# Conditioned masked attention with RMS normalisation and a quaternion output mix

A Trainium2 kernel in Tile, and a series of changes to it. Each change is traced through the code, then its result is given.

For eight batches the kernel computes 16-head attention over the last 128 keys, projects, normalises by RMS, adds the residual and mixes four chunks per output; `wide_path` covers other masks at run time. Weights, inputs and keys are split into high and low float32r parts, and `passes` gives the operands of three summed matmuls for each projection product. `narrow_path` runs steps `g` from -3 to 32, and `spread` sorts the operations of a step by position, so projections, maxima, scores and outputs of different chunks interleave. `tc.manual_schedule` keeps PE in code order, and the Trainium skill's page "TensorE: Matmul & The Clock Gate" states that matmuls start and complete in program order. SBUF tiles share tagged slots from `BUFS`, the eight PSUM banks are shared by five tags, and a slot passes on only after the last access to its tile.

## The inputs

The reference program's inputs, by name, type and shape:

~~~text
x: float32 [8, 512, 512]
cond_256: float32 [8, 128]
mask_SxS_bk1: bool [512, 512]
L0_cond_Wq: float32 [512, 512]
L0_cond_Wk: float32 [512, 512]
L0_cond_Wv: float32 [512, 512]
L0_cond_Wo: float32 [512, 512]
L0_cond_rms_scale: float32 [512]
L0_cond_Wc: float32 [1024, 128]
L0_cond_bc: float32 [1024]
L1_cond_q_right: float32 [4, 128]
L1_cond_spectral_gate: float32 [1, 1, 1, 128]
~~~

## The kernel

This version passes the check below.

~~~python
from contextlib import ExitStack
import concourse.bass as bass
import concourse.tile as tile
from concourse import mybir
from concourse._compat import with_exitstack
F32 = mybir.dt.float32
FR = mybir.dt.float32r
I32 = mybir.dt.int32
U8 = mybir.dt.uint8
AF = mybir.ActivationFunctionType
ALU = mybir.AluOpType
AX = mybir.AxisListType
PSUM = bass.MemoryType.PSUM
DRAM = bass.MemoryType.DRAM
B, S, E, P = 8, 512, 512, 128
H, D = 16, 32
NC = E // P
KL = 128
K0 = S - KL
SCALE = D ** -0.5
NEG = -1.0e30
def f32(ap):
    return ap.bitcast(F32)
def small_constants(nc, new, sb, ps, params, wb, mod, nm):
    cond, rms, wc, bc, qr, gate = params
    condT = sb.tile([P, B], F32, name="condT")
    nc.sync.dma_start(condT, cond)
    wcT = new("qh", "wcT", F32, (P, 2 * E))
    nc.sync.dma_start(wcT, wc)
    bcT = sb.tile([P, 8], F32, name="bcT")
    nc.sync.dma_start(bcT, bc)
    rmsT = sb.tile([P, NC], F32, name="rmsT")
    nc.sync.dma_start(rmsT, rms)
    qrT = sb.tile([P, 4], F32, name="qrT")
    nc.sync.dma_start(qrT, qr)
    gateT = sb.tile([P, 1], F32, name="gateT")
    nc.sync.dma_start(gateT, gate)
    sl = sb.tile([P, B], F32, name="sl")
    nc.scalar.activation(sl, condT, AF.Exp, scale=-1.0)
    nc.vector.tensor_scalar_add(sl, sl, 1.0)
    nc.vector.reciprocal(sl, sl)
    nc.vector.tensor_mul(sl, sl, condT)
    pm = ps.tile([P, 8, B], F32, name="pm", tag="pp")
    for j in range(8):
        nc.tensor.matmul(pm[:, j, :], wcT[:, j * P:(j + 1) * P], sl, start=True, stop=True)
    nc.vector.tensor_tensor(mod, pm, bcT.unsqueeze(2).to_broadcast([P, 8, B]), ALU.add)
    nc.vector.tensor_scalar(wb, mod[:, 4:8, :], -1.0, -1.0, ALU.mult, ALU.add)
    nc.vector.tensor_tensor(wb, wb, rmsT.unsqueeze(2).to_broadcast([P, NC, B]), ALU.mult)
    sq = sb.tile([P, B], F32, name="sqq")
    nn = sb.tile([P, 2], F32, name="nn")
    nc.vector.tensor_mul(sq, condT, condT)
    nc.vector.tensor_reduce(nn[:, 0:1], sq, AX.X, ALU.add)
    sq2 = sb.tile([P, 4], F32, name="sq2")
    nc.vector.tensor_mul(sq2, qrT, qrT)
    nc.vector.tensor_reduce(nn[:, 1:2], sq2, AX.X, ALU.add)
    nc.vector.tensor_scalar_add(nn, nn, 1.0e-8)
    rn = sb.tile([P, 2], F32, name="rn")
    tn = sb.tile([P, 2], F32, name="tn")
    nc.scalar.activation(rn, nn, AF.Ln)
    nc.scalar.activation(rn, rn, AF.Exp, scale=-0.5)
    for _ in range(2):
        nc.vector.tensor_mul(tn, rn, rn)
        nc.vector.tensor_mul(tn, tn, nn)
        nc.vector.tensor_scalar(tn, tn, -0.5, 1.5, ALU.mult, ALU.add)
        nc.vector.tensor_mul(rn, rn, tn)
    ql = sb.tile([P, 2, 4], F32, name="ql4")
    qq = sb.tile([P, 2, 4], F32, name="qr4")
    nc.vector.tensor_scalar(ql[:, 0, :], condT[:, 0:4], rn[:, 0:1], None, ALU.mult)
    nc.vector.tensor_scalar(ql[:, 1, :], ql[:, 0, :], -1.0, None, ALU.mult)
    nc.vector.tensor_scalar(qq[:, 0, :], qrT, rn[:, 1:2], None, ALU.mult)
    nc.vector.tensor_scalar(qq[:, 0, :], qq[:, 0, :], gateT, None, ALU.mult)
    nc.vector.tensor_scalar(qq[:, 1, :], qq[:, 0, :], -1.0, None, ALU.mult)
    left = [[(0, 0), (1, 1), (2, 1), (3, 1)], [(1, 0), (0, 0), (3, 1), (2, 0)],
            [(2, 0), (3, 0), (0, 0), (1, 1)], [(3, 0), (2, 1), (1, 0), (0, 0)]]
    right = [[(0, 0), (1, 0), (2, 0), (3, 0)], [(1, 1), (0, 0), (3, 1), (2, 0)],
             [(2, 1), (3, 0), (0, 0), (1, 1)], [(3, 1), (2, 1), (1, 0), (0, 0)]]
    lm = sb.tile([P, 4, 4], F32, name="lm")
    rm = sb.tile([P, 4, 4], F32, name="rm")
    for i in range(4):
        for j in range(4):
            c, s = left[i][j]
            nc.vector.tensor_copy(lm[:, i, j:j + 1], ql[:, s, c:c + 1])
            c, s = right[i][j]
            nc.vector.tensor_copy(rm[:, i, j:j + 1], qq[:, s, c:c + 1])
    tm = sb.tile([P, 4, 4], F32, name="tm")
    for k in range(4):
        dst = nm if k == 0 else tm
        nc.vector.tensor_tensor(dst, lm[:, :, k:k + 1].to_broadcast([P, 4, 4]),
                                rm[:, k:k + 1, :].to_broadcast([P, 4, 4]), ALU.mult)
        if k:
            nc.vector.tensor_add(nm, nm, tm)
    for i in range(4):
        nc.vector.tensor_scalar_add(nm[:, i, i:i + 1], nm[:, i, i:i + 1], 1.0)
@with_exitstack
def tile_kernel(ctx, tc, xT, xk, cond, mask, wq, wk, wv, wo, rms, wc, bc, qr, gate, cst, hot, yT):
    nc = tc.nc
    nc.scalar.preload_act_table_set("natural_log_exp_and_others")
    cs = ctx.enter_context(tc.tile_pool(name="cs", bufs=1))
    fi = cs.tile([1, 1], I32, name="fi")
    consts = cs.tile([P, 2 * P + 1], F32, name="consts")
    nc.sync.dma_start(consts, cst)
    ident, iota = consts[:, 0:P], consts[:, P:2 * P + 1]
    ones = cs.tile([P, P], F32, name="ones")
    nc.vector.memset(ones, 1.0)
    eps = cs.tile([P, 1], F32, name="eps")
    nc.vector.memset(eps, 1.0e-6)
    wb = cs.tile([P, NC, B], F32, name="wb")
    mod = cs.tile([P, 8, B], F32, name="mod")
    nm = cs.tile([P, 4, 4], F32, name="nm")
    shared = (ident, ones, eps, wb, mod, nm)
    params = (cond, rms, wc, bc, qr, gate)
    narrow_path(tc, xT, xk, mask, wq, wk, wv, wo, iota, hot, params, yT, shared, fi)
    wide = nc.values_load(fi[0:1, 0:1], min_val=0, max_val=1 << 26)
    with tc.If(wide > 0):
        wide_path(tc, xT, mask, wq, wk, wv, wo, yT, shared)
def read_mask(nc, new, sb, ps, mask, iota, ident, ones, fi, sel, deadb):
    m0 = new("mt", "m0", U8)
    mc = sb.tile([P, 1], U8, name="mc")
    nc.sync.dma_start(m0[:, K0:S], mask[0:1, K0:S].to_broadcast([P, KL]))
    nc.sync.dma_start(mc, mask[0:1, K0:S].rearrange("o t -> t o"))
    m0f = new("nw2", "m0f")
    nc.vector.tensor_copy(deadb, m0[:, K0:S])
    livec = sb.tile([P, 1], F32, name="livec")
    nc.vector.tensor_copy(livec, mc)
    fl = sb.tile([P, 4], F32, name="fl")
    nc.vector.tensor_reduce(fl[:, 2:3], deadb, AX.X, ALU.min)
    nc.vector.tensor_scalar(deadb, deadb, fl[:, 2:3], None, ALU.subtract)
    nc.vector.tensor_scalar(livec, livec, fl[:, 2:3], -1.0, ALU.subtract, ALU.mult)
    nc.vector.tensor_scalar(livec, livec, 1.0, None, ALU.add)
    lv = new("nw", "lv", F32, (P, KL))
    nc.vector.tensor_scalar(lv, deadb, -1.0, 1.0, ALU.mult, ALU.add)
    nc.vector.tensor_mul(lv, lv, iota[:, 0:P])
    nc.vector.tensor_reduce(fl[:, 3:4], lv, AX.X, ALU.max)
    oh = sb.tile([P, 1], F32, name="oh")
    nc.vector.tensor_mul(oh, livec, iota[:, P:P + 1])
    nc.vector.tensor_tensor(oh, oh, fl[:, 3:4], ALU.is_equal)
    nc.vector.tensor_scalar(sel, ident, livec, None, ALU.mult)
    nc.vector.scalar_tensor_tensor(sel, deadb, oh, sel, ALU.mult, ALU.add)
    def flag():
        mk = new("nw2", "mk", U8, (P, NC, S))
        nc.sync.dma_start(mk, mask.rearrange("(c p) t -> p c t", p=P))
        nc.sync.dma_start(m0[:, 0:K0], mask[0:1, 0:K0].to_broadcast([P, K0]))
        nc.vector.tensor_copy(m0f[:, 0:K0], m0[:, 0:K0])
        nc.vector.tensor_reduce(fl[:, 1:2], m0f[:, 0:K0], AX.X, ALU.add)
        nc.vector.tensor_scalar(fl[:, 2:3], fl[:, 2:3], float(K0), None, ALU.add)
        nc.vector.tensor_tensor(fl[:, 2:3], fl[:, 2:3], fl[:, 1:2], ALU.subtract)
        for c in range(NC):
            df = new("nw", f"df{c}")
            nc.vector.tensor_tensor(df, mk[:, c, :], m0, ALU.not_equal)
            nc.vector.tensor_reduce(fl[:, 0:1], df, AX.X, ALU.add)
            nc.vector.tensor_add(fl[:, 2:3], fl[:, 2:3], fl[:, 0:1])
        pf = ps.tile([1, 1], F32, name="pf", tag="pp")
        nc.tensor.matmul(pf, fl[:, 2:3], ones[:, 0:1], start=True, stop=True)
        nc.vector.tensor_copy(fi, pf)
    return flag
def finish_rstd(nc, pss, ssq, v, r, ones, eps, eng):
    nc.tensor.matmul(pss, ones, ssq, start=True, stop=True)
    nc.scalar.activation(v, pss, AF.Identity, bias=eps, scale=1.0 / E)
    nc.scalar.activation(r, v, AF.Ln)
    nc.scalar.activation(r, r, AF.Exp, scale=-0.5)
    eng.tensor_tensor(v, v, r, ALU.mult)
    eng.tensor_tensor(v, v, r, ALU.mult)
    eng.tensor_scalar(v, v, -0.5, 1.5, ALU.mult, ALU.add)
    eng.tensor_tensor(r, r, v, ALU.mult)
def finish_x1(nc, o, r, x, b, c, wb, mod):
    nc.vector.tensor_tensor(o, o, r, ALU.mult)
    nc.scalar.activation(o, o, AF.Identity, bias=mod[:, c, b:b + 1], scale=wb[:, c, b:b + 1])
    nc.gpsimd.tensor_tensor(o, o, x, ALU.add)
def finish_y(nc, y, x1, b, i, nm, yT):
    nc.scalar.activation(y, x1[0], AF.Copy, scale=nm[:, i, 0:1])
    for j in range(1, NC):
        nc.vector.scalar_tensor_tensor(y, x1[j], nm[:, i, j:j + 1], y, ALU.mult, ALU.add)
    nc.sync.dma_start(yT[b, :, i, :], y)
def narrow_path(tc, xT, xk, mask, wq, wk, wv, wo, iota, hot, params, yT, shared, fi):
    nc = tc.nc
    ident, ones, eps, wb, mod, nm = shared
    with ExitStack() as ctx:
        keep = ctx.enter_context(tc.tile_pool(name="keep", bufs=1))
        sb = ctx.enter_context(tc.tile_pool(name="sb", bufs=1))
        dr = ctx.enter_context(tc.tile_pool(name="dr", bufs=1, space=DRAM))
        ps = ctx.enter_context(tc.tile_pool(name="ps", bufs=2, space=PSUM))
        BUFS = {"raw": 2, "a": 12, "wq": 16, "qh": 2, "ql": 1, "xh": 6, "xl": 6, "o": 8, "p": 6, "y": 2,
                "nw": 2, "nw2": 2, "v": 2, "xres": 1, "mt": 1, "mx": 2, "ss": 1, "rstd": 1}
        def new(tag, name, dt=F32, shape=(P, S)):
            return sb.tile(list(shape), dt, name=name, tag=tag, bufs=BUFS[tag])
        qst = [keep.tile([P, 4, 2, S], FR, name=f"qst{i}") for i in range(2)]
        kst = [keep.tile([P, 4, 2, KL], FR, name=f"kst{i}") for i in range(2)]
        kbd = [keep.tile([P, 2, 4, KL], FR, name=f"kbd{i}") for i in range(2)]
        sel = keep.tile([P, P], F32, name="sel")
        deadb = keep.tile([P, KL], F32, name="deadb")
        kd = [dr.tile([B, 2, P, 2, KL], F32, name=f"kd{i}") for i in range(2)]
        vd = dr.tile([B, P, E], F32, name="vd")
        split = {}
        ctx.enter_context(tc.manual_schedule(engines={mybir.EngineType.PE}))
        flag = read_mask(nc, new, keep, ps, mask, iota, ident, ones, fi, sel, deadb)
        def load_split(key, w, tag, engs, stage=("raw", "raw")):
            split[key] = ([], [])
            for c in range(NC):
                if c % 2 == 0:
                    raw = new(stage[c // 2], f"raw_{key}{c}", F32, (P, 2, E))
                    nc.sync.dma_start(raw, w[:, c:c + 2, :])
                h = new(tag, f"{key}h{c}", FR)
                l = new(tag, f"{key}l{c}", FR)
                nc.scalar.copy(h, raw[:, c % 2, :])
                engs[c % len(engs)].tensor_tensor(l, raw[:, c % 2, :], f32(h), ALU.subtract)
                split[key][0].append(h)
                split[key][1].append(l)
        GB = 4
        xr = {}
        xks = {}
        def load_xk(g):
            for i in range(GB):
                if g == 0:
                    xr[g, i] = new("o", f"xr{g}{i}")
                else:
                    if i % 2 == 0:
                        t = new("qh", f"xr{g}{i}", F32, (P, 2, E))
                    xr[g, i] = t[:, i % 2, :]
                nc.sync.dma_start(xr[g, i], xk[g * GB + i])
        def gather(g):
            for e in range(NC):
                h = new("o" if g else "xh", f"xkh{g}{e}", FR, (P, GB, KL))
                l = new("o" if g else "xl", f"xkl{g}{e}", FR, (P, GB, KL))
                pg = ps.tile([P, GB, KL], F32, name=f"pg{g}{e}", tag="pp")
                for i in range(GB):
                    nc.tensor.matmul(pg[:, i, :], xr[g, i][:, e * P:(e + 1) * P], sel, start=True, stop=True)
                nc.scalar.copy(h, pg)
                nc.vector.tensor_tensor(l, pg, f32(h), ALU.subtract)
                xks[g, e] = (h, l)
        def passes(key, x, e):
            (h, l), (xh, xl) = (split[key][0][e], split[key][1][e]), x
            return (h, xh), (l, xh), (h, xl)
        def key_chunk(g, c):
            if True:
                pk = ps.tile([P, GB, KL], F32, name=f"pk{g}{c}", tag="pm" if c % 2 else "ps")
                for e in range(NC):
                    for n, (w, x) in enumerate(passes("k", xks[g, e], e)):
                        nc.tensor.matmul(pk, w[:, c * P:(c + 1) * P], x,
                                         start=(e == 0 and n == 0), stop=(e == NC - 1 and n == 2))
                kh = new("p", f"kh{g}{c}", FR, (P, GB, KL))
                kl = new("p", f"kl{g}{c}", FR, (P, GB, KL))
                nc.scalar.copy(kh, pk)
                nc.vector.tensor_tensor(kl, pk, f32(kh), ALU.subtract)
                for n, t in enumerate((kh, kl)):
                    nc.sync.dma_start(kd[n][g * GB:(g + 1) * GB, c // 2, :, c % 2, :].rearrange("b p t -> p b t"), f32(t))
        def value_part(g, i):
            if True:
                pv = ps.tile([P, E], F32, name=f"pv{g}{i}", tag="pp")
                for e in range(NC):
                    for n, (w, x) in enumerate(passes("v", xks[g, e], e)):
                        nc.tensor.matmul(pv, x[:, i, :], w,
                                         start=(e == 0 and n == 0), stop=(e == NC - 1 and n == 2))
                vs = new("y", f"vs{g}{i}")
                nc.scalar.copy(vs, pv)
                nc.sync.dma_start(vd[g * GB + i], vs)
        load_xk(0)
        load_split("k", wk, "a", [nc.gpsimd, nc.vector])
        gather(0)
        load_split("q", wq, "wq", [nc.vector, nc.gpsimd], ("ql", "xres"))
        for c in range(NC):
            key_chunk(0, c)
        NS = B * NC
        x_split, q_pair, q_max, p_of, v_of, a_of, o_of, ssum, x_res, rs = {}, {}, {}, {}, {}, {}, {}, {}, {}, {}
        po_of = {}
        def split_x(b, e0):
            raw = new("raw", f"xraw{b}_{e0}", F32, (P, 2, S))
            nc.sync.dma_start(raw, xT[b, :, e0:e0 + 2, :])
            for e in (e0, e0 + 1):
                early = b == 0 and e0
                h = new("a" if early else "xh", f"xh{b}_{e}", FR)
                l = new("a" if early else "xl", f"xl{b}_{e}", FR)
                nc.scalar.copy(h, raw[:, e - e0, :])
                (nc.gpsimd if b or e % 2 else nc.vector).tensor_tensor(l, raw[:, e - e0, :], f32(h), ALU.subtract)
                x_split[b, e] = (h, l)
        def load_keys(p):
            b, i = p // 2, p % 2
            for n, src in enumerate((0, 0, 1)):
                nc.sync.dma_start(f32(kst[i][32 * n:32 * n + 32]).rearrange("d h c t -> d h (c t)"),
                                  kd[src][b, i].rearrange("(h d) c t -> d h (c t)", d=D))
        def load_diagonals(p):
            b, i = p // 2, p % 2
            for h in range(4):
                nc.sync.dma_start(f32(kbd[i][32 * h:32 * h + 32, :, h, :]), kd[0][b, i, 32 * h:32 * h + 32])
        def load_values(b):
            v_of[b] = new("v", f"v{b}")
            nc.sync.dma_start(v_of[b], vd[b])
        def q_ops(g):
            b, c = divmod(g, NC)
            p, cc = divmod(g, 2)
            if cc == 0:
                q_pair[p] = (new("qh", f"qh{p}", FR, (P, 2, S)), new("ql", f"ql{p}", FR, (P, 2, S)))
            pq = ps.tile([P, S], F32, name=f"pq{g}", tag="pp")
            def mm(e, n):
                w, x = passes("q", x_split[b, e], e)[n]
                nc.tensor.matmul(pq, w[:, c * P:(c + 1) * P], x,
                                 start=(e == 0 and n == 0), stop=(e == NC - 1 and n == 2))
            def end():
                qh, ql = q_pair[p]
                nc.scalar.copy(qh[:, cc, :], pq)
                nc.vector.tensor_tensor(ql[:, cc, :], pq, f32(qh[:, cc, :]), ALU.subtract)
            return [lambda e=e, n=n: mm(e, n) for e in range(NC) for n in range(3)] + [end]
        def stack_q(p):
            qh, ql = q_pair[p]
            for n, t in enumerate((qh, ql, qh)):
                for h in range(4):
                    nc.sync.dma_start(f32(qst[p % 2][32 * n:32 * n + 32, h, :, :]), f32(t[32 * h:32 * h + 32, :, :]))
        def max_ops(g):
            p, cc = divmod(g, 2)
            if cc == 0:
                q_max[p] = new("mx", f"mx{p}", F32, (P, NC, 4, 2))
            mx = q_max[p]
            def one(sc):
                pm = ps.tile([P, 4, KL], F32, name=f"pm{g}_{sc}", tag="pm")
                nc.tensor.matmul(pm, q_pair[p][0][:, cc, sc * P:(sc + 1) * P], kbd[p % 2][:, cc, :, :],
                                 start=True, stop=True)
                nc.vector.tensor_reduce(mx[:, sc, :, cc], pm, AX.X, ALU.max)
            return [lambda sc=sc: one(sc) for sc in range(NC)]
        def stack_max(p):
            mx = q_max[p]
            pt = ps.tile([8, S], F32, name=f"pt{p}", tag="pm")
            for sc in range(NC):
                nc.tensor.transpose(pt[:, sc * P:(sc + 1) * P], mx[:, sc].rearrange("p h c -> p (h c)"), ident)
            mt = new("mt", f"mt{p}", FR, (8, S))
            nc.scalar.copy(mt, pt)
            nc.sync.dma_start(f32(qst[p % 2][96:104]).rearrange("p h c s -> p (h c) s"),
                              f32(mt).unsqueeze(1).to_broadcast([8, 8, S]))
        def st_ops(g):
            p, cc = divmod(g, 2)
            p_of[g] = []
            def one(h):
                pst = ps.tile([P, S], F32, name=f"pst{g}_{h}", tag="ps")
                nc.tensor.matmul(pst, kst[p % 2][0:105, h, cc, :], qst[p % 2][0:105, h, cc, :],
                                 start=True, stop=True)
                pr = new("p", f"p{g}_{h}")
                nc.scalar.activation(pr, pst, AF.Exp, scale=SCALE)
                p_of[g].append(pr)
            return [lambda h=h: one(h) for h in range(4)]
        def av(g):
            b, c = divmod(g, NC)
            pav = ps.tile([P, S], F32, name=f"pav{g}", tag="pav", bufs=1)
            psm = ps.tile([P, S], F32, name=f"psm{g}", tag="psm", bufs=1)
            for h in (3, 2, 1, 0):
                nc.tensor.matmul(psm[32 * h:32 * h + 32, :], ones[:, 0:32], p_of[g][h], start=True, stop=True,
                                 tile_position=(0, 32 * h))
            for h in (3, 2, 1, 0):
                nc.tensor.matmul(pav[32 * h:32 * h + 32, :], v_of[b][:, c * P + 32 * h:c * P + 32 * h + 32],
                                 p_of[g][h], start=True, stop=True, tile_position=(0, 32 * h))
            r = new("nw", f"r{g}")
            t = new("nw2", f"t{g}")
            nc.scalar.activation(r, psm, AF.Ln)
            nc.scalar.activation(r, r, AF.Exp, scale=-1.0)
            nc.vector.tensor_tensor(t, psm, r, ALU.mult)
            nc.vector.scalar_tensor_tensor(r, t, 2.0, r, ALU.subtract, ALU.mult)
            nc.vector.tensor_tensor(t, pav, r, ALU.mult)
            ah = new("a", f"ah{g}", FR)
            al = new("a", f"al{g}", FR)
            nc.gpsimd.tensor_scalar(ah, t, 1.0, 0.0, ALU.mult, ALU.add)
            nc.gpsimd.tensor_tensor(al, t, f32(ah), ALU.subtract)
            a_of[g] = (ah, al)
        def wo_mm(b, oc, e, n):
            if (b, oc) not in po_of:
                tag = "pp" if b < B - 1 or oc > 1 else "pm"
                po_of[b, oc] = ps.tile([P, S], F32, name=f"po{b}_{oc}", tag=tag)
            w, a = passes("o", a_of[b * NC + e], e)[n]
            nc.tensor.matmul(po_of[b, oc], w[:, oc * P:(oc + 1) * P], a,
                             start=(e == 0 and n == 0), stop=(e == NC - 1 and n == 2))
        def wo_end(b, oc):
            po = po_of[b, oc]
            o = o_of[b, oc] = new("o", f"o{b}_{oc}")
            nc.scalar.copy(o, po)
            if oc == 0:
                ssum[b] = new("ss", f"ss{b}")
                nc.scalar.activation(ssum[b], po, AF.Square)
            else:
                q = new("nw", f"sq{b}_{oc}")
                nc.scalar.activation(q, po, AF.Square)
                nc.gpsimd.tensor_tensor(ssum[b], ssum[b], q, ALU.add)
        def wo_ops(b, oc):
            return ([lambda e=e, n=n: wo_mm(b, oc, e, n) for e in range(NC) for n in range(3)]
                    + [lambda: wo_end(b, oc)])
        def rstd_of(b):
            rs[b] = new("rstd", f"rstd{b}")
            pss = ps.tile([P, S], F32, name=f"pss{b}", tag="pp" if b < B - 3 else "ps")
            finish_rstd(nc, pss, ssum[b], new("nw", f"v{b}"), rs[b], ones, eps,
                        nc.gpsimd if b < B - 1 else nc.vector)
        def load_res(b, c):
            t = new("xres", f"xres{b}_{c}", F32, (P, 2, S))
            nc.sync.dma_start(t, xT[b, :, c:c + 2, :])
            x_res[b, c], x_res[b, c + 1] = t[:, 0, :], t[:, 1, :]
        def x1(b, c):
            finish_x1(nc, o_of[b, c], rs[b], x_res[b, c], b, c, wb, mod)
        def y_out(b, i):
            finish_y(nc, new("y", f"y{b}_{i}"), [o_of[b, c] for c in range(NC)], b, i, nm, yT)
        def spread(streams):
            at = []
            for k, (ops, lo, hi) in enumerate(streams):
                for n, op in enumerate(ops):
                    at.append((lo + (hi - lo) * (n + 0.5) / len(ops), k, n, op))
            for _, _, _, op in sorted(at, key=lambda t: t[:3]):
                op()
        def at_batch(g, lag):
            b, i = divmod(g - lag, NC)
            return (b, i) if 0 <= b < B else (None, i)
        def last_rows():
            hotf = new("ql", "hotf", F32, (8, 8 * KL))
            hotr = new("xres", "hotr", FR, (8, 8 * KL))
            biasr = new("rstd", "biasr", FR, (1, KL))
            nc.sync.dma_start(hotf, hot)
            nc.scalar.copy(hotr, hotf)
            nc.scalar.activation(biasr, deadb[0:1, :], AF.Copy, scale=NEG)
            for i in range(2):
                nc.gpsimd.memset(f32(kbd[i]), 0.0)
                nc.sync.dma_start(f32(qst[i][104:105]).rearrange("p h c (k t) -> p (h c k) t", t=P),
                                  ones[0:1, :].unsqueeze(1).to_broadcast([1, 8 * NC, P]))
                nc.sync.dma_start(f32(kst[i][96:104]).rearrange("p h c k -> p (h c k)"), f32(hotr))
                nc.sync.dma_start(f32(kst[i][104:105]).rearrange("p h c k -> p (h c) k"),
                                  f32(biasr).unsqueeze(1).to_broadcast([1, 8, KL]))
        def last_batch():
            b = B - 1
            xs = []
            for c in (0, 2):
                load_res(b, c)
            for oc in range(NC):
                for n in range(3):
                    wo_mm(b, oc, NC - 1, n)
            pss = ps.tile([P, S], F32, name=f"pss{b}", tag="ps")
            for oc in range(NC):
                po = po_of[b, oc]
                q = new("nw" if oc % 2 else "nw2", f"sq{b}_{oc}")
                nc.scalar.activation(q, po, AF.Square)
                nc.tensor.matmul(pss, ones, q, start=(oc == 0), stop=(oc == NC - 1))
                o_of[b, oc] = new("xh", f"o{b}_{oc}")
                nc.vector.tensor_copy(o_of[b, oc], po)
            v, r = new("nw", f"v{b}"), new("rstd", f"rstd{b}")
            nc.scalar.activation(v, pss, AF.Identity, bias=eps, scale=1.0 / E)
            nc.scalar.activation(r, v, AF.Ln)
            nc.scalar.activation(r, r, AF.Exp, scale=-0.5)
            nc.vector.tensor_tensor(v, v, r, ALU.mult)
            nc.vector.scalar_tensor_tensor(v, v, -0.5, r, ALU.mult, ALU.mult)
            nc.vector.scalar_tensor_tensor(r, v, 1.5, r, ALU.add, ALU.mult)
            rs[b] = r
            for c in range(NC):
                x1(b, c)
            for i in range(NC):
                y_out(b, i)
        for g in range(-3, NS + 1):
            st = []
            pr, odd = divmod(g, 2)
            if g == -3:
                split_x(0, 0)
                split_x(0, 2)
                load_split("v", wv, "wq", [nc.gpsimd, nc.vector], ("ql", "xres"))
                load_xk(1)
                last_rows()
            if -3 <= g < 0:
                st.append(([lambda i=i: value_part(0, i) for i in ((0, 1), (2,), (3,))[g + 3]], 0.2, 0.8))
                st.append(([(lambda: gather(1)) if g == -3 else (lambda: None)]
                           + [lambda c=c: key_chunk(1, c) for c in ((0,), (1,), (2, 3))[g + 3]], 0.2, 1.0))
            if 0 <= g < 4:
                st.append(([lambda: value_part(1, g)], 0.4, 1.0))
            if g == 0:
                st.append(([lambda: small_constants(nc, new, keep, ps, params, wb, mod, nm)], 0.9, 1.0))
            if g == -2:
                st.append(([flag], 0.9, 1.0))
            if g == 4:
                st.append(([lambda: load_split("o", wo, "wq", [nc.gpsimd, nc.vector])], 0.0, 0.2))
            if 0 <= g - 1 < NS:
                st.append(([lambda: av(g - 1)], 0.08, 0.12))
            if odd and 0 <= pr + 2 < NS // 2:
                st.append(([lambda: load_diagonals(pr + 2)], 0.0, 0.05))
            if not odd and 0 <= pr < NS // 2:
                st.append(([lambda: stack_max(pr)], 0.05, 0.05))
            if not odd and 0 <= pr + 1 < NS // 2:
                st.append(([lambda: load_keys(pr + 1)], 0.0, 0.05))
                st.append(([lambda: stack_q(pr + 1)], 1.0, 1.0))
            if 0 <= g + 3 < NS:
                st.append((q_ops(g + 3), 0.05, 0.6))
            b, i = divmod(g + 4, NC)
            if 0 < b < B and i == 0:
                st.append(([lambda e=e: split_x(b, e) for e in (0, 2)], 0.0, 0.7))
            bv, i = divmod(g + 1, NC)
            if bv < B and g >= -1 and i == 0:
                st.append(([lambda: load_values(bv)], 0.5, 0.6))
            if 0 <= g < NS:
                st.append((st_ops(g), 0.15 if odd else 0.35, 0.95))
            if 0 <= g + 2 < NS:
                st.append((max_ops(g + 2), 0.1, 0.9))
            bw, i = divmod(g - 5, NC)
            if bw >= 0 and g < 29:
                st.append((wo_ops(bw, i), 0.4, 1.0))
            if g in (29, 30):
                for oc in ((0, 1), (2, 3))[g - 29]:
                    st.append((wo_ops(B - 2, oc), 0.1, 0.9))
            if g in (31, 32):
                st.append(([lambda oc=oc, e=e, n=n: wo_mm(B - 1, oc, e, n) for e in range(g - 29)
                            for oc in ((0, 1), (2, 3))[g - 31] for n in range(3)], 0.2, 1.0))
                if g == 32:
                    st.append(([lambda oc=oc, n=n: wo_mm(B - 1, oc, 2, n) for oc in (0, 1) for n in range(3)], 0.2, 1.0))
            bf, i = divmod(g - 9, NC)
            fin = [lambda b: load_res(b, 0), rstd_of, lambda b: x1(b, 0), lambda b: x1(b, 1), lambda b: load_res(b, 2),
                   lambda b: x1(b, 2), lambda b: x1(b, 3), lambda b: y_out(b, 0), lambda b: y_out(b, 1),
                   lambda b: y_out(b, 2), lambda b: y_out(b, 3)]
            if bf >= 0 and g < 29:
                st.append(([lambda f=f: f(bf) for f in (fin[0:5], fin[5:8], fin[8:10], fin[10:])[i]], 0.0, 0.9))
            if 29 <= g < 33:
                st.append(([lambda f=f: f(B - 3 + (g - 29) // 2) for f in (fin[0:7], fin[7:])[(g - 29) % 2]], 0.0, 0.9))
            spread(st)
        last_batch()
def wide_path(tc, xT, mask, wq, wk, wv, wo, yT, shared):
    nc = tc.nc
    ident, ones, eps, wb, mod, nm = shared
    with ExitStack() as ctx:
        sb = ctx.enter_context(tc.tile_pool(name="wsb", bufs=1))
        ps = ctx.enter_context(tc.tile_pool(name="wps", bufs=2, space=PSUM))
        w = {}
        for key, src in (("q", wq), ("k", wk), ("v", wv), ("o", wo)):
            w[key] = sb.tile([P, NC, E], F32, name=f"w_{key}")
            nc.sync.dma_start(w[key], src)
        mk = sb.tile([P, NC, S], U8, name="wmk")
        nc.sync.dma_start(mk, mask.rearrange("(c p) t -> p c t", p=P))
        mb = sb.tile([P, NC, S], F32, name="wmb")
        nc.vector.tensor_copy(mb, mk)
        nc.vector.tensor_scalar(mb, mb, NEG, None, ALU.mult)
        for b in range(B):
            x = sb.tile([P, NC, S], F32, name=f"wx{b}", tag="wx")
            nc.sync.dma_start(x, xT[b])
            qk = {}
            for key in ("q", "k"):
                t = qk[key] = sb.tile([P, NC, S], F32, name=f"w{key}T{b}", tag=f"w{key}T")
                for c in range(NC):
                    pp = ps.tile([P, S], F32, name=f"wp{key}{b}{c}", tag="pp")
                    for e in range(NC):
                        nc.tensor.matmul(pp, w[key][:, e, c * P:(c + 1) * P], x[:, e, :],
                                         start=(e == 0), stop=(e == NC - 1))
                    nc.scalar.copy(t[:, c, :], pp)
            v = sb.tile([P, NC, E], F32, name=f"wv{b}", tag="wvv")
            for c in range(NC):
                pp = ps.tile([P, E], F32, name=f"wpv{b}{c}", tag="pp")
                for e in range(NC):
                    nc.tensor.matmul(pp, x[:, e, c * P:(c + 1) * P], w["v"][:, e, :],
                                     start=(e == 0), stop=(e == NC - 1))
                nc.scalar.copy(v[:, c, :], pp)
            a = sb.tile([P, NC, S], F32, name=f"wa{b}", tag="wa")
            for h in range(H):
                c, r0 = h // 4, 32 * (h % 4)
                pt = sb.tile([P, NC, S], F32, name=f"wpt{b}{h}", tag="wpt", bufs=2)
                for sc in range(NC):
                    pss = ps.tile([P, S], F32, name=f"wps{b}{h}{sc}", tag="pm")
                    nc.tensor.matmul(pss, qk["q"][r0:r0 + 32, c, sc * P:(sc + 1) * P], qk["k"][r0:r0 + 32, c, :],
                                     start=True, stop=True, tile_position=(r0, 0))
                    s = sb.tile([P, S], F32, name=f"ws{b}{h}{sc}", tag="ws", bufs=2)
                    nc.vector.scalar_tensor_tensor(s, pss, SCALE, mb[:, sc, :], ALU.mult, ALU.add)
                    st = sb.tile([P, 3], F32, name=f"wst{b}{h}{sc}", tag="wst", bufs=2)
                    nc.vector.tensor_reduce(st[:, 0:1], s, AX.X, ALU.max)
                    nc.vector.tensor_scalar(st[:, 1:2], st[:, 0:1], 0.1 * NEG, -1.0, ALU.max, ALU.mult)
                    nc.scalar.activation(s, s, AF.Exp, bias=st[:, 1:2])
                    nc.vector.tensor_reduce(st[:, 2:3], s, AX.X, ALU.add)
                    nc.vector.reciprocal(st[:, 2:3], st[:, 2:3])
                    nc.vector.tensor_scalar(s, s, st[:, 2:3], -1.0, ALU.mult, ALU.mult)
                    ptr = ps.tile([P, NC, P], F32, name=f"wptr{b}{h}{sc}", tag="ps")
                    for kc in range(NC):
                        nc.tensor.transpose(ptr[:, kc, :], s[:, kc * P:(kc + 1) * P], ident)
                    nc.scalar.copy(pt[:, :, sc * P:(sc + 1) * P], ptr)
                pav = ps.tile([32, S], F32, name=f"wpav{b}{h}", tag="pav", bufs=1)
                for kc in range(NC):
                    nc.tensor.matmul(pav, v[:, kc, 32 * h:32 * h + 32], pt[:, kc, :],
                                     start=(kc == 0), stop=(kc == NC - 1))
                ah = sb.tile([32, S], F32, name=f"wah{b}{h}", tag="wah", bufs=2)
                nc.scalar.copy(ah, pav)
                nc.sync.dma_start(a[r0:r0 + 32, c, :], ah)
            ss = sb.tile([P, S], F32, name=f"wss{b}", tag="wss")
            os = []
            for oc in range(NC):
                pp = ps.tile([P, S], F32, name=f"wpo{b}{oc}", tag="pp")
                for e in range(NC):
                    nc.tensor.matmul(pp, w["o"][:, e, oc * P:(oc + 1) * P], a[:, e, :],
                                     start=(e == 0), stop=(e == NC - 1))
                o = sb.tile([P, S], F32, name=f"wo{b}{oc}", tag="wo", bufs=4)
                nc.scalar.copy(o, pp)
                os.append(o)
                if oc == 0:
                    nc.scalar.activation(ss, o, AF.Square)
                else:
                    q = sb.tile([P, S], F32, name=f"wsq{b}{oc}", tag="wsq")
                    nc.scalar.activation(q, o, AF.Square)
                    nc.vector.tensor_add(ss, ss, q)
            v = sb.tile([P, S], F32, name=f"wms{b}", tag="wsq")
            r = sb.tile([P, S], F32, name=f"wr{b}", tag="wr")
            pss = ps.tile([P, S], F32, name=f"wpss{b}", tag="pp")
            finish_rstd(nc, pss, ss, v, r, ones, eps, nc.vector)
            for c in range(NC):
                finish_x1(nc, os[c], r, x[:, c, :], b, c, wb, mod)
            for i in range(NC):
                finish_y(nc, sb.tile([P, S], F32, name=f"wy{b}{i}", tag="wy", bufs=2), os, b, i, nm, yT)
def kernel(x, cond_256, mask_SxS_bk1, L0_cond_Wq, L0_cond_Wk, L0_cond_Wv, L0_cond_Wo, L0_cond_rms_scale,
           L0_cond_Wc, L0_cond_bc, L1_cond_q_right, L1_cond_spectral_gate):
    import numpy as np
    import concourse.bacc as bacc
    from concourse.bass_utils import run_bass_kernel_spmd
    def lay(w):
        return np.asarray(w).T.reshape(NC, P, E).transpose(1, 0, 2)
    x = np.asarray(x)
    cst = np.zeros((P, 2 * P + 1), np.float32)
    cst[:, 0:P] = np.eye(P)
    cst[:, P:2 * P] = np.arange(1, P + 1)
    cst[:, 2 * P] = np.arange(1, P + 1)
    hot = np.zeros((8, 8, KL), np.float32)
    hot[np.arange(8), np.arange(8)] = -1.0
    host = {
        "xT": x.transpose(0, 2, 1).reshape(B, NC, P, S).transpose(0, 2, 1, 3),
        "xk": x[:, K0:, :],
        "cond": np.asarray(cond_256).T,
        "mask": np.asarray(mask_SxS_bk1),
        "wq": lay(L0_cond_Wq),
        "wk": lay(L0_cond_Wk),
        "wv": lay(L0_cond_Wv),
        "wo": lay(L0_cond_Wo),
        "rms": np.asarray(L0_cond_rms_scale).reshape(NC, P).T,
        "wc": np.asarray(L0_cond_Wc).T,
        "bc": np.asarray(L0_cond_bc).reshape(8, P).T,
        "qr": np.asarray(L1_cond_q_right).T,
        "gate": np.asarray(L1_cond_spectral_gate).reshape(1, P).T,
        "cst": cst,
        "hot": hot.reshape(8, 8 * KL),
    }
    nc = bacc.Bacc("TRN2", target_bir_lowering=False, num_devices=1)
    arrays, args = {}, []
    for name, a in host.items():
        a = np.ascontiguousarray(a)
        arrays[f"in_{name}"] = a
        args.append(nc.dram_tensor(f"in_{name}", a.shape, mybir.dt.from_np(a.dtype), kind="ExternalInput").ap())
    args.append(nc.dram_tensor("out_y", (B, P, NC, S), F32, kind="ExternalOutput").ap())
    with tile.TileContext(nc, schedule_with_timeline_sim=True) as tc:
        tile_kernel(tc, *args)
    r = run_bass_kernel_spmd(nc, [arrays], core_ids=[0])
    y = np.asarray(r.results[0]["out_y"])
    return y.transpose(0, 3, 2, 1).reshape(B, S, E)
~~~

## The check

Each version is built for the chip and then run in the instruction-level simulator with its race detector on. The run must end, and the outputs must be finite and agree with the reference within bounds. A version can fail by a data race (a PSUM bank conflict among them), a semaphore race, a deadlock, NaN or inf, wrong values, a read of memory that it has not written, or a refusal by the build. The simulator fills memory that was never written with NaN and refuses most reads of bytes that still belong to an earlier tile. Tile gives a tile its slot at its first write; tiles of one tag take their slots in the order in which the code first writes them, while other ready work may be reordered; a deadlock over slots is found when the kernel is built.

## Change 1, to the kernel above

~~~diff
--- before.py
+++ after.py
@@ -219,8 +219,8 @@
                 nc.sync.dma_start(xr[g, i], xk[g * GB + i])
         def gather(g):
             for e in range(NC):
-                h = new("o" if g else "xh", f"xkh{g}{e}", FR, (P, GB, KL))
-                l = new("o" if g else "xl", f"xkl{g}{e}", FR, (P, GB, KL))
+                h = new("xh", f"xkh{g}{e}", FR, (P, GB, KL))
+                l = new("xl", f"xkl{g}{e}", FR, (P, GB, KL))
                 pg = ps.tile([P, GB, KL], F32, name=f"pg{g}{e}", tag="pp")
                 for i in range(GB):
                     nc.tensor.matmul(pg[:, i, :], xr[g, i][:, e * P:(e + 1) * P], sel, start=True, stop=True)
~~~

The change makes `gather(1)` take its eight split tiles from the tags "xh" and "xl", six buffers each, instead of from "o". Two things are to be checked: whether the "xh" and "xl" slots that `gather(1)` needs are released by matmuls standing ahead of it in the PE order, and whether `split_x` for batch 1 can still obtain its slots after the last reader of `xks[1, e]`.

Tag "xh" has six buffers. `gather(0)` fills four with `xkh00` to `xkh03`, and `split_x(0, 0)` fills two with `xh0_0` and `xh0_1`. In step -3 `gather(1)` sits at 0.4. `value_part(0, 1)` follows at 0.65, parts 2 and 3 come in steps -2 and -1, and `q_ops(1)` to `q_ops(3)` follow too. All six tiles therefore have readers behind `gather(1)` on PE, and `nc.scalar.copy(h, pg)` for `xkh10` gets no slot.

That copy must read `pg10`, so `pg10` keeps one of two "pp" buffers. `pq0` keeps the other: eight of its twelve matmuls stand before 0.4, four after. The matmul into `pg11` finds no buffer, and PE stops. PE waits for "pp", "pp" waits for the copy, the copy waits for "xh", and "xh" waits for matmuls behind on PE.

Batch 1 holds a second cycle: `xh1_2` needs a slot that `xks[1, e]` keeps until `value_part(1, 3)` in step 3, while `q_ops(4)` reads it in step 1. Step -3 comes first.

Verdict: it deadlocks.

Result: the version deadlocked.

~~~text
DeadlockException: Deadlock detected!
Tile raw_o0_1133 (needed by I-1134, InstDMACopy from kernel.py::201) is waiting for a slot of tag 'raw' of pool 'sb' (bufs=2); all of that tag's slots are held by xraw1_0_652, xraw1_2_680.
Tile pg11_377 (needed by I-378, InstMatmult from kernel.py::226) is waiting for a slot of tag 'pp' of pool 'ps' (bufs=2); all of that tag's slots are held by pg10_368, pq0_337.
Tile xkh10_366 (needed by I-373, InstTensorCopy from kernel.py::227) is waiting for a slot of tag 'xh' of pool 'sb' (bufs=6); all of that tag's slots are held by xh0_0_277, xh0_1_281, xkh00_143, xkh01_152, xkh02_161, xkh03_170.
Tile xres0_2_1751 (needed by I-1752, InstDMACopy from kernel.py::388) is waiting for a slot of tag 'xres' of pool 'sb' (bufs=1); all of that tag's slots are held by xres0_0_1664.
[cut]
~~~

## Change 2, to the kernel above

~~~diff
--- before.py
+++ after.py
@@ -193,11 +193,11 @@
         split = {}
         ctx.enter_context(tc.manual_schedule(engines={mybir.EngineType.PE}))
         flag = read_mask(nc, new, keep, ps, mask, iota, ident, ones, fi, sel, deadb)
-        def load_split(key, w, tag, engs, stage=("raw", "raw")):
+        def load_split(key, w, tag, engs):
             split[key] = ([], [])
             for c in range(NC):
                 if c % 2 == 0:
-                    raw = new(stage[c // 2], f"raw_{key}{c}", F32, (P, 2, E))
+                    raw = new("raw", f"raw_{key}{c}", F32, (P, 2, E))
                     nc.sync.dma_start(raw, w[:, c:c + 2, :])
                 h = new(tag, f"{key}h{c}", FR)
                 l = new(tag, f"{key}l{c}", FR)
@@ -256,7 +256,8 @@
         load_xk(0)
         load_split("k", wk, "a", [nc.gpsimd, nc.vector])
         gather(0)
-        load_split("q", wq, "wq", [nc.vector, nc.gpsimd], ("ql", "xres"))
+        load_xk(1)
+        load_split("q", wq, "wq", [nc.gpsimd, nc.vector])
         for c in range(NC):
             key_chunk(0, c)
         NS = B * NC
@@ -270,7 +271,7 @@
                 h = new("a" if early else "xh", f"xh{b}_{e}", FR)
                 l = new("a" if early else "xl", f"xl{b}_{e}", FR)
                 nc.scalar.copy(h, raw[:, e - e0, :])
-                (nc.gpsimd if b or e % 2 else nc.vector).tensor_tensor(l, raw[:, e - e0, :], f32(h), ALU.subtract)
+                nc.gpsimd.tensor_tensor(l, raw[:, e - e0, :], f32(h), ALU.subtract)
                 x_split[b, e] = (h, l)
         def load_keys(p):
             b, i = p // 2, p % 2
@@ -449,8 +450,7 @@
             if g == -3:
                 split_x(0, 0)
                 split_x(0, 2)
-                load_split("v", wv, "wq", [nc.gpsimd, nc.vector], ("ql", "xres"))
-                load_xk(1)
+                load_split("v", wv, "wq", [nc.gpsimd, nc.vector])
                 last_rows()
             if -3 <= g < 0:
                 st.append(([lambda i=i: value_part(0, i) for i in ((0, 1), (2,), (3,))[g + 3]], 0.2, 0.8))
@@ -473,6 +473,8 @@
             if not odd and 0 <= pr + 1 < NS // 2:
                 st.append(([lambda: load_keys(pr + 1)], 0.0, 0.05))
                 st.append(([lambda: stack_q(pr + 1)], 1.0, 1.0))
+            if odd and 0 <= pr + 1 < NS // 2:
+                st.append(([lambda: stack_max(pr + 1)], 1.1, 1.1))
             if 0 <= g + 3 < NS:
                 st.append((q_ops(g + 3), 0.05, 0.6))
             b, i = divmod(g + 4, NC)
@@ -482,9 +484,9 @@
             if bv < B and g >= -1 and i == 0:
                 st.append(([lambda: load_values(bv)], 0.5, 0.6))
             if 0 <= g < NS:
-                st.append((st_ops(g), 0.15 if odd else 0.35, 0.95))
+                st.append((st_ops(g), 0.15, 0.95))
             if 0 <= g + 2 < NS:
-                st.append((max_ops(g + 2), 0.1, 0.9))
+                st.append((max_ops(g + 2), 0.1, 1.0))
             bw, i = divmod(g - 5, NC)
             if bw >= 0 and g < 29:
                 st.append((wo_ops(bw, i), 0.4, 1.0))
~~~

The change stages all weights through "raw", moves `load_xk(1)` ahead of the q split, shifts subtractions to GpSimd, adds a second `stack_max` call per pair and retimes `st_ops` and `max_ops`. Two things are to be checked: whether both `stack_max` calls read a complete `q_max[p]` and write `qst` before `st_ops` reads it, and whether the early "qh" tiles are released before `q_pair` needs them.

For pair p, `max_ops(2p)` runs in step 2p-2 and `max_ops(2p+1)` in step 2p-1, its last operation at 0.89. They fill all eight (`sc`, `cc`) parts of `q_max[p]`. `stack_max(p)` stands at 1.1 of step 2p-1 and again at 0.05 of step 2p, while `st_ops(2p)` starts at 0.25. Both calls follow a complete `q_max[p]` and write equal rows 96 to 103 before the read. The single "mt" buffer held `m0`, which `flag` last reads in step -2, ahead of `stack_max(0)` in step -1.

`load_xk(1)` takes both "qh" buffers, and the matmuls of `gather(1)` at 0.4 of step -3 read them. `qh0` is first written by `end` of `q_ops(0)`, at 0.58. `gather(1)` does not need `qh0`: `pq0` keeps one "pp" buffer, `pg10` to `pg13` pass through the other, and the results go to "o", where `gather(0)` has released `xr`.

The "raw" tiles drain into free buffers: q and v fill 16 of "wq", k and early x 12 of "a", and `xh0_0` and `xh0_1` the last two of "xh", with "xl" alike. No drain waits for PE work behind it.

Verdict: it passes the check.

Result: the version passed the check.

## Change 3, on top of change 2

~~~diff
--- before.py
+++ after.py
@@ -465,11 +465,9 @@
             if g == 4:
                 st.append(([lambda: load_split("o", wo, "wq", [nc.gpsimd, nc.vector])], 0.0, 0.2))
             if 0 <= g - 1 < NS:
-                st.append(([lambda: av(g - 1)], 0.08, 0.12))
+                st.append(([lambda: av(g - 1)], 0.0, 0.1))
             if odd and 0 <= pr + 2 < NS // 2:
                 st.append(([lambda: load_diagonals(pr + 2)], 0.0, 0.05))
-            if not odd and 0 <= pr < NS // 2:
-                st.append(([lambda: stack_max(pr)], 0.05, 0.05))
             if not odd and 0 <= pr + 1 < NS // 2:
                 st.append(([lambda: load_keys(pr + 1)], 0.0, 0.05))
                 st.append(([lambda: stack_q(pr + 1)], 1.0, 1.0))
@@ -484,9 +482,9 @@
             if bv < B and g >= -1 and i == 0:
                 st.append(([lambda: load_values(bv)], 0.5, 0.6))
             if 0 <= g < NS:
-                st.append((st_ops(g), 0.15, 0.95))
+                st.append((st_ops(g), 0.15 if odd else 0.35, 0.95))
             if 0 <= g + 2 < NS:
-                st.append((max_ops(g + 2), 0.1, 1.0))
+                st.append((max_ops(g + 2), 0.1, 0.9))
             bw, i = divmod(g - 5, NC)
             if bw >= 0 and g < 29:
                 st.append((wo_ops(bw, i), 0.4, 1.0))
~~~

The change drops the even-step `stack_max(pr)`, leaving the odd-step call at 1.1, moves `av(g - 1)` earlier, and restores the former `st_ops` and `max_ops` windows. Two things are to be checked: whether every pair, the first included, has its `stack_max` after all its `max_ops` and before its `st_ops`, and whether `av` at its new position finds `p_of[g - 1]` complete and `psm` and `pav` free.

`if odd and 0 <= pr + 1 < NS // 2:` calls `stack_max(p)` in step 2p-1, from step -1 for pair 0 to step 29 for pair 15. `max_ops(2p)` belongs to step 2p-2. `max_ops(2p+1)` belongs to step 2p-1 and ends at 0.8, before 1.1. `st_ops(2p)` starts at 0.425 of step 2p. Each pair thus has its maxima, then one write of rows 96 to 103, then the scores. `stack_q(p)` wrote rows 0 to 95 at 1.0 of step 2p-2, and `last_rows` wrote row 104.

`p_of[g - 1]` receives its four tiles in step g-1, the last at 0.875 or 0.85. `av(g - 1)` stands at 0.05 of step g, so the list is complete.

`psm` and `pav` have one buffer each. Their previous readers are the Ln activation and the vector products of `av(g - 2)`, issued in step g-1; they write `r` and `t`. Where `ah` must wait for one of twelve "a" buffers, `t` still has two "nw2" buffers, enough until `wo_ops(b, 3)`, in step 4b+8 or for batch 6 in step 30, frees the old pairs. `psm` and `pav` become free without PE work behind `av`.

Verdict: it passes the check.

Result: the version passed the check.

## Change 4, on top of change 2

~~~diff
--- before.py
+++ after.py
@@ -465,11 +465,9 @@
             if g == 4:
                 st.append(([lambda: load_split("o", wo, "wq", [nc.gpsimd, nc.vector])], 0.0, 0.2))
             if 0 <= g - 1 < NS:
-                st.append(([lambda: av(g - 1)], 0.08, 0.12))
+                st.append(([lambda: av(g - 1)], 0.0, 0.1))
             if odd and 0 <= pr + 2 < NS // 2:
                 st.append(([lambda: load_diagonals(pr + 2)], 0.0, 0.05))
-            if not odd and 0 <= pr < NS // 2:
-                st.append(([lambda: stack_max(pr)], 0.05, 0.05))
             if not odd and 0 <= pr + 1 < NS // 2:
                 st.append(([lambda: load_keys(pr + 1)], 0.0, 0.05))
                 st.append(([lambda: stack_q(pr + 1)], 1.0, 1.0))
~~~

The change removes the even-step `stack_max(pr)`, so only the odd-step call at 1.1 remains, and moves `av(g - 1)` to the window 0.0 to 0.1. Two things are to be checked: whether rows 96 to 103 of `qst` are written for each pair before `st_ops` from 0.15 reads them, and whether the six "p" buffers suffice with `av` and `st_ops` issued in this order.

The score matmul reads rows `0:105` of `qst[p % 2]`. `stack_q(p)` writes rows 0 to 95 at 1.0 of step 2p-2, and `last_rows` writes row 104 in step -3. Rows 96 to 103 come from `stack_max(p)` at 1.1 of step 2p-1, after `max_ops(2p+1)` ended at 0.89. `st_ops(2p)` starts at 0.25 of step 2p. The condition `0 <= pr + 1 < NS // 2` holds at odd steps -1 to 29, which gives all 16 pairs. The earlier readers of the same `qst` buffer end with step 2p-3. For pair 0 the "mt" buffer is free, since `flag` reads `m0` last in step -2.

`st_ops(g)` writes four "p" tiles at 0.25, 0.45, 0.65 and 0.85, and `av(g - 1)` now stands at 0.05. When step g begins, four of six buffers hold `p_of[g - 1]`. Two new tiles take the free buffers. The other two need buffers that the eight matmuls of `av(g - 1)` release, and these stand ahead of every score matmul of step g on PE. The last `kh` and `kl` of step -1 leave by their DMAs to `kd`, so step 0 gets its buffers too.

Verdict: it passes the check.

Result: the version passed the check.

## Change 5, on top of change 4

~~~diff
--- before.py
+++ after.py
@@ -193,7 +193,7 @@
         split = {}
         ctx.enter_context(tc.manual_schedule(engines={mybir.EngineType.PE}))
         flag = read_mask(nc, new, keep, ps, mask, iota, ident, ones, fi, sel, deadb)
-        def load_split(key, w, tag, engs):
+        def load_split(key, w, tag, engs, stage=("raw", "raw")):
             split[key] = ([], [])
             for c in range(NC):
                 if c % 2 == 0:
@@ -256,8 +256,7 @@
         load_xk(0)
         load_split("k", wk, "a", [nc.gpsimd, nc.vector])
         gather(0)
-        load_xk(1)
-        load_split("q", wq, "wq", [nc.gpsimd, nc.vector])
+        load_split("q", wq, "wq", [nc.vector, nc.gpsimd], ("ql", "xres"))
         for c in range(NC):
             key_chunk(0, c)
         NS = B * NC
@@ -450,7 +449,8 @@
             if g == -3:
                 split_x(0, 0)
                 split_x(0, 2)
-                load_split("v", wv, "wq", [nc.gpsimd, nc.vector])
+                load_split("v", wv, "wq", [nc.gpsimd, nc.vector], ("ql", "xres"))
+                load_xk(1)
                 last_rows()
             if -3 <= g < 0:
                 st.append(([lambda i=i: value_part(0, i) for i in ((0, 1), (2,), (3,))[g + 3]], 0.2, 0.8))
~~~

The change adds a `stage` parameter to `load_split`, whose body still allocates from "raw", passes it for q and v, swaps the q subtraction engines, and moves `load_xk(1)` after the v split. Two things are to be checked: whether the two "raw" buffers serve the q, x and v loads in order without a wait cycle, and whether the `load_xk(1)` tiles in "qh" are written before `gather(1)` and released before `q_pair[0]`.

The body still says `new("raw", f"raw_{key}{c}", F32, (P, 2, E))`, so `stage` is not read and the order in "raw" is k, q, `xraw0_0`, `xraw0_2`, v, two tiles for each weight. A tile is released by two ScalarE copies and two subtractions. Their targets are free: q and v fill 8 + 8 of 16 "wq" buffers, `xh0_0` and `xh0_1` join four `xkh` tiles in six "xh" buffers, with "xl" alike, and k with early x fills 8 + 4 of 12 "a" buffers. No release waits for a matmul behind it, so the two "raw" buffers turn over in order. The swapped engines for q only exchange which of Vector and GpSimd subtracts each chunk.

`load_xk(1)` now stands after the v split in step -3 and is the first user of "qh", with both buffers free. It is called before `spread`, and `gather(1)` reads its tiles at 0.4. `qh0` is first written by `end` of `q_ops(0)` at 0.58. The matmuls of `gather(1)` precede the last four of `pq0` on PE and use "pp" and "o", so both buffers are released before `q_pair[0]` needs one.

Verdict: it passes the check.

Result: the version passed the check.
